# A change to a kernel

A Trainium2 kernel in Tile for eight cores. Each change is traced through the code before it is run; then its result is given, and at the end why.

## The inputs

From the reference program:

~~~python
kernel_name = 'mk_hybrid_d1_jaxref_r8_50ffb7'
~~~

The reference program's inputs, by name, type and shape, before any split over the cores:

~~~text
L0_attn_a_x: bfloat16 [16, 256, 128]
L0_attn_a_Wq: bfloat16 [128, 128]
L0_attn_a_Wk: bfloat16 [128, 128]
L0_attn_a_Wv: bfloat16 [128, 128]
L0_attn_a_Wo: bfloat16 [128, 128]
L0_attn_a_bo: bfloat16 [128]
L0_attn_a_rel_emb: bfloat16 [32, 16]
L0_attn_b_Wq: bfloat16 [128, 1024]
L0_attn_b_Wkv: bfloat16 [128, 2048]
L0_attn_b_Wout: bfloat16 [1024, 128]
L0_attn_b_bout: bfloat16 [128]
L0_ffn_gate_w: bfloat16 [16, 128]
L0_ffn_Wg: bfloat16 [16, 256, 128]
L0_ffn_Wu: bfloat16 [16, 256, 128]
L0_ffn_Wd: bfloat16 [16, 128, 256]
L0_ffn_Ws_g: bfloat16 [256, 128]
L0_ffn_Ws_u: bfloat16 [256, 128]
L0_ffn_Ws_d: bfloat16 [128, 256]
~~~

## The kernel

This version passes the check below.

~~~python
import math
from contextlib import nullcontext
import ml_dtypes
import numpy as np
import concourse.bass as bass
from concourse import mybir
from concourse.ap import AP
F32 = mybir.dt.float32
BF = mybir.dt.bfloat16
FH = mybir.dt.float16
FR = mybir.dt.float32r
U32 = mybir.dt.uint32
ACTF = mybir.ActivationFunctionType
OP = mybir.AluOpType
AX = mybir.AxisListType
PSUM = bass.MemoryType.PSUM
NEG = -1.0e30
ACTE = mybir.EngineType.Activation
def input_shard_spec():
    return {"L0_attn_a_x": (("core_a", "core_b", "hbm"), None, None)}
def _const_arrays():
    cols = {}
    parts = []
    pos = 0
    def put(name, a):
        nonlocal pos
        full = np.zeros((128, a.shape[1]), np.float32)
        full[: a.shape[0]] = a
        cols[name] = (pos, a.shape[1])
        parts.append(full)
        pos += a.shape[1]
    put("ident", np.eye(128, dtype=np.float32))
    put("rev", np.eye(128, dtype=np.float32)[::-1])
    split = pos
    p = np.arange(128)
    put("triu", (p[:, None] <= p[None, :]).astype(np.float32))
    e = np.arange(16)
    put("wmask", np.tile((e[None, None, :] == 4 * np.arange(4)[None, :, None] + (p // 32)[:, None, None]).reshape(128, 64), (1, 1)).astype(np.float32))
    put("slot", np.tile(np.repeat(np.arange(1, 33, dtype=np.float32), 16)[None, :], (128, 1)))
    pair = (p % 32) // 2
    inv = 1.0 / 10000.0 ** (np.arange(0, 32, 2, dtype=np.float64) / 32)
    ang = np.arange(256)[None, :] * inv[pair][:, None]
    put("cos", np.cos(ang))
    put("sin", np.sin(ang) * np.where(p % 2 == 0, -1.0, 1.0)[:, None])
    n = np.arange(384) - 127
    nn = np.maximum(n, 1).astype(np.float32)
    large = 16 + (np.log(nn / np.float32(16)).astype(np.float32) / np.float32(math.log(8.0)) * np.float32(16)).astype(np.int32)
    bucket = np.where(n < 16, np.maximum(n, 0), np.minimum(large, 31))
    oh = np.zeros((33, 384), np.float32)
    for m in range(384):
        if n[m] >= 0:
            oh[bucket[m], m] = 1.0
        else:
            oh[32, m] = NEG
    return np.concatenate(parts, axis=1).astype(ml_dtypes.bfloat16), cols, split, oh.astype(ml_dtypes.bfloat16)
def chain(*gens):
    for g in gens:
        yield from g
def drive(*streams):
    todo = [[t, n, g] for n, (t, g) in enumerate(streams)]
    while todo:
        cur = min(todo, key=lambda e: (e[0], e[1]))
        try:
            cur[0] += next(cur[2])
        except StopIteration:
            todo.remove(cur)
class Gen:
    def __init__(self, tc, ins, outs, pools):
        self.tc, self.nc, self.ins, self.outs = tc, tc.nc, ins, outs
        self.per, self.wk, self.sm, self.ps2, self.ps1 = pools
    def cst(self, name, rows=128):
        o, w = self.cols[name]
        return self.ct[0:rows, o : o + w]
    def setup(self):
        nc, per, ins = self.nc, self.per, self.ins
        arr, self.cols, cut, buck = _const_arrays()
        xb = per.tile([128, 4, 128], BF, name="xb")
        xs = ins["L0_attn_a_x"][:].rearrange("b (s p) d -> p b s d", p=128)
        self.ct = per.tile([128, arr.shape[1]], BF, name="ct")
        tab = nc.inline_tensor(arr, name="cst_tab")
        btab = nc.inline_tensor(buck, name="cst_bucket")
        bk = per.tile([33, 384], BF, name="bk")
        rel = per.tile([33, 16], BF, name="rel")
        nc.vector.memset(rel[:], 1.0)
        wa = per.tile([128, 4, 128], BF, name="wa")
        self.wa = wa
        nc.sync.dma_start(out=bk[:], in_=btab[:])
        nc.scalar.dma_start(out=rel[0:32, :], in_=ins["L0_attn_a_rel_emb"][:])
        nc.sync.dma_start(out=xb[:, 0:2, :], in_=xs[:, 0])
        nc.scalar.dma_start(out=self.ct[:, 0:cut], in_=tab[:, 0:cut])
        nc.scalar.dma_start(out=wa[:, 1, :], in_=ins["L0_attn_a_Wk"][:])
        nc.scalar.dma_start(out=wa[:, 0, :], in_=ins["L0_attn_a_Wq"][:])
        nc.scalar.dma_start(out=wa[:, 2, :], in_=ins["L0_attn_a_Wv"][:])
        self.xb = xb
        self.x = [per.tile([128, 2, 128], F32, name=f"x{b}") for b in range(2)]
        self.den = per.tile([128, 134], F32, name="den")
        self.ones = per.tile([128, 128], BF, name="ones")
        nc.vector.memset(self.ones[:], 1.0)
        self.warm = per.tile([128, 512], BF, name="warm")
        nc.vector.memset(self.warm[:], 1.0)
        self.mhalf = per.tile([128, 2], F32, name="mhalf")
        nc.vector.memset(self.mhalf[:], -0.5)
        self.onesf = per.tile([16, 128], F32, name="onesf")
        nc.vector.memset(self.onesf[:], 1.0)
        self.va = []
        for b in range(2):
            v = per.tile([128, 2, 16, 18], FH, name=f"va{b}")
            nc.vector.memset(v[:], 1.0)
            self.va.append(v)
        self.wkm = per.tile([128, 4, 128], BF, name="wkm")
        nc.vector.memset(self.wkm[:], 0.0)
        for k in range(4):
            nc.vector.tensor_copy(
                self.wkm[:, k].rearrange("p (g k e) -> p g k e", g=4, k=4)[:, :, k, :],
                wa[:, 1, :].rearrange("p (g k e) -> p g k e", g=4, k=4)[:, :, k, :],
            )
        pt = self.ps1.tile([128, 512], F32, name="pj")
        nc.tensor.matmul(pt[0:16, 0:384], lhsT=rel[:], rhs=bk[:], start=True, stop=True)
        tb = per.tile([16, 384], BF, name="tb")
        nc.scalar.copy(tb[:], pt[0:16, 0:384])
        wp = self.ps1.tile([128, 512], F32, name="pj")
        for _ in range(8):
            nc.tensor.matmul(wp[:], lhsT=self.ones[:], rhs=self.warm[:], start=True, stop=True)
        scr = nc.dram_tensor("toeplitz", [16, 384], BF)
        nc.sync.dma_start(out=scr[:], in_=tb[:])
        self.tp = per.tile([128, 16, 256], BF, name="tp")
        for k in range(4):
            nc.sync.dma_start(out=self.tp[:, k:16:4, :], in_=AP(scr, 384 * k, [[1, 128], [384 * 4, 4], [1, 256]]))
        nc.sync.dma_start(out=xb[:, 2:4, :], in_=xs[:, 1])
        nc.sync.dma_start(out=wa[:, 3, :], in_=ins["L0_attn_a_Wo"][:])
        bias = per.tile([1, 2, 128], BF, name="bias")
        nc.sync.dma_start(out=bias[:, 0, :], in_=ins["L0_attn_a_bo"][:].rearrange("(o d) -> o d", o=1))
        nc.sync.dma_start(out=bias[:, 1, :], in_=ins["L0_attn_b_bout"][:].rearrange("(o d) -> o d", o=1))
        self.bias = bias
        def transposed(name, src, rows, cols):
            t = per.tile([128, cols // 128, rows], BF, name=name)
            nc.sync.dma_start_transpose(out=t[:], in_=src)
            return t
        nc.sync.dma_start(out=self.ct[:, cut:], in_=tab[:, cut:])
        self.gwT = transposed("gwT", ins["L0_ffn_gate_w"][:], 16, 128)
        self.wsg = transposed("wsg", ins["L0_ffn_Ws_g"][:], 256, 128)
        self.wsu = transposed("wsu", ins["L0_ffn_Ws_u"][:], 256, 128)
        self.wg = transposed("wg", ins["L0_ffn_Wg"][:].rearrange("e f d -> (e f) d"), 4096, 128)
        self.wu = transposed("wu", ins["L0_ffn_Wu"][:].rearrange("e f d -> (e f) d"), 4096, 128)
        self.wsd = transposed("wsd", ins["L0_ffn_Ws_d"][:], 128, 256)
        self.wd = transposed("wd", ins["L0_ffn_Wd"][:].rearrange("e d f -> (e d) f"), 2048, 256)
        wq = per.tile([128, 1024], BF, name="wq")
        nc.sync.dma_start(out=wq[:], in_=ins["L0_attn_b_Wq"][:])
        wkv = per.tile([128, 2048], BF, name="wkv")
        nc.sync.dma_start(out=wkv[:], in_=ins["L0_attn_b_Wkv"][:])
        self.wo = per.tile([128, 8, 128], BF, name="wo")
        nc.sync.dma_start(out=self.wo[:], in_=ins["L0_attn_b_Wout"][:].rearrange("(c p) d -> p c d", p=128))
        self.wqk = (wq, wkv)
        self.wv = wkv
    def consts_a(self):
        nc, per = self.nc, self.per
        self.identf = per.tile([128, 128], F32, name="identf")
        nc.vector.tensor_copy(self.identf[:], self.cst("ident"))
    def consts_late(self):
        nc, per = self.nc, self.per
        self.woa = per.tile([128, 128], F32, name="woa")
        nc.gpsimd.tensor_copy(self.woa[:], self.wa[:, 3, :])
        self.identh = per.tile([128, 128], FH, name="identh")
        nc.gpsimd.tensor_copy(self.identh[:], self.cst("ident"))
        self.gwf = per.tile([128, 16], F32, name="gwf")
        self.mean = per.tile([128, 128], BF, name="mean")
        nc.gpsimd.memset(self.mean[:], 1.0 / 128)
    def gate_weights(self):
        nc = self.nc
        with self.tc.issue_after(self.mark):
            pt = self.ps1.tile([128, 512], F32, name="pj")
            nc.tensor.matmul(pt[:, 0:16], lhsT=self.mean[:], rhs=self.gwT[:, 0, :], start=True, stop=True)
        nc.vector.tensor_tensor(self.gwf[:], self.gwT[:, 0, :], pt[:, 0:16], OP.subtract)
    def rope_weights(self):
        nc, per = self.nc, self.per
        self.wrot = per.tile([128, 2, 3, 512], BF, name="wrot")
        for i, w in enumerate(self.wqk):
            w4 = w[:, 0:1024].rearrange("p (h v r two) -> p h v r two", h=16, v=2, two=2)
            o = self.wrot[:, i].rearrange("p v (h r two) -> p v h r two", h=16, two=2)
            nc.gpsimd.tensor_copy(o[:, 0], w4[:, :, 0])
            nc.gpsimd.tensor_copy(o[:, 1, :, :, 0], w4[:, :, 0, :, 1])
            nc.gpsimd.tensor_copy(o[:, 1, :, :, 1], w4[:, :, 0, :, 0])
            nc.gpsimd.tensor_copy(o[:, 2], w4[:, :, 1])
    def load_x(self, b):
        self.nc.vector.tensor_copy(self.x[b][:], self.xb[:, 2 * b : 2 * b + 2, :])
    def stats(self, b, mult=1.0):
        nc, sm = self.nc, self.sm
        x = self.x[b]
        st = sm.tile([128, 2, 6], F32, name="st")
        mv = sm.tile([128, 2, 2], F32, name="mv")
        for s in range(2):
            nc.vector.bn_stats(out=st[:, s, :], in_=x[:, s, :])
        for s in range(2):
            nc.vector.bn_aggr(out=mv[:, s, :], in_=st[:, s, :])
        ve = sm.tile([128, 2], F32, name="ve")
        nc.vector.tensor_scalar(ve[:], mv[:, :, 1], scalar1=1e-5, scalar2=mult, op0=OP.add, op1=OP.mult)
        rs = sm.tile([128, 2], F32, name="rs")
        nc.gpsimd.tensor_tensor(rs[:], ve[:], self.mhalf[:], OP.pow)
        return mv, rs
    def norm(self, b, dtype, mult=1.0, eng=None, st=None):
        nc, wk = self.nc, self.wk
        x = self.x[b]
        mv, rs = st or self.stats(b, mult)
        xn = wk.tile([128, 2, 128], dtype, name="xn" if dtype == F32 else "xnh")
        for s in range(2):
            (eng or nc.vector).tensor_scalar(xn[:, s, :], x[:, s, :], scalar1=mv[:, s, 0:1], scalar2=rs[:, s : s + 1], op0=OP.subtract, op1=OP.mult)
        return xn
    def flip(self, xn):
        pt = self.ps1.tile([128, 512], F32, name="pj")
        for s in range(2):
            self.nc.tensor.transpose(pt[:, s * 128 : s * 128 + 128], in_=xn[:, s, :], identity=self.identf[:])
        return pt[:, 0:256]
    def transpose_to(self, dst, srcs, copy, dtype=BF):
        pt = self.ps1.tile([128, 1024], dtype, name="pj")
        n = len(srcs) * 128
        for i, s in enumerate(srcs):
            self.nc.tensor.transpose(pt[:, i * 128 : i * 128 + 128], in_=s, identity=self.identh[:] if dtype == FH else self.cst("ident"))
        copy(dst, pt[:, 0:n])
    def row_max_neg(self, mx):
        nc = self.nc
        nm = self.sm.tile([128, 2, 16], BF, name="nm")
        nc.vector.tensor_scalar(nm[:], mx[:], scalar1=-1.0, scalar2=None, op0=OP.mult)
        pt = self.ps1.tile([128, 1024], BF, name="pj")
        for qt in range(2):
            nc.tensor.transpose(pt[0:16, qt * 128 : qt * 128 + 128], in_=nm[:, qt, :], identity=self.cst("ident"))
        o = self.wk.tile([128, 256], BF, name="nmT")
        nc.vector.memset(o[:], 0.0)
        nc.vector.tensor_copy(o[0:16, :], pt[0:16, 0:256])
        return o
    def pick(self, h):
        return self.cst("ident")[:, h : h + 1].to_broadcast([128, 128])
    def check(self, flag):
        nc, sm = self.nc, self.sm
        cl = self.wk.tile([128, 134], F32, name="cl", tag="den")
        nc.vector.tensor_scalar(cl[:, 0:64], self.den[:, 0:64], scalar1=1e-25, scalar2=1e3, op0=OP.max, op1=OP.min)
        nc.vector.tensor_scalar(cl[:, 64:134], self.den[:, 64:134], scalar1=1e-25, scalar2=1e25, op0=OP.max, op1=OP.min)
        nc.vector.tensor_tensor(cl[:], cl[:], self.den[:], OP.not_equal)
        bad = sm.tile([128, 1], BF, name="bad")
        nc.vector.tensor_reduce(out=bad[:], in_=cl[:], axis=AX.X, op=OP.max)
        pt = self.ps1.tile([128, 512], F32, name="pj")
        nc.tensor.matmul(pt[0:1, 0:1], lhsT=bad[:], rhs=self.ones[:, 0:1], start=True, stop=True)
        nc.vector.tensor_copy(flag, pt[0:1, 0:1])
    def bias_a(self, sc, h0, mark=None):
        nc = self.nc
        rev = self.cst("rev")
        with self.tc.issue_after(mark) if mark else nullcontext():
            for gg in range(2):
                h = h0 + 4 * gg
                nc.tensor.matmul(sc[:, gg, 0:256], lhsT=rev, rhs=self.tp[:, h, :], start=True, stop=False, skip_group_check=True)
                nc.tensor.matmul(sc[:, gg, 256:384], lhsT=rev, rhs=self.tp[:, h, 0:128], start=False, stop=False, skip_group_check=True)
    def attn_a(self, b, safe):
        nc, wk, sm = self.nc, self.wk, self.sm
        x, va = self.x[b], self.va[b]
        xT = self.flip(self.norm(b, F32, mult=8 ** 0.5))
        hi = wk.tile([128, 256], BF, name="hi")
        lo = wk.tile([128, 256], BF, name="lo")
        nc.scalar.copy(hi[:], xT)
        nc.vector.tensor_tensor(lo[:], xT, hi[:], OP.subtract)
        hl = (hi, lo)
        yield 3.5
        pq = self.ps1.tile([128, 512], F32, name="pj")
        for k in range(2):
            nc.tensor.matmul(pq[:, 0:256], lhsT=self.wa[:, 0, :], rhs=hl[k][:], start=k == 0, stop=k == 1)
        qT = wk.tile([128, 256], FR, name="qT")
        nc.vector.tensor_copy(qT[:], pq[:, 0:256])
        pk = self.ps2.tile([128, 4, 256], F32, name="sc")
        for t in range(4):
            for k in range(2):
                last = nc.tensor.matmul(pk[:, t, :], lhsT=self.wkm[:, t, :], rhs=hl[k][:], start=k == 0, stop=k == 1)
        self.mark = last.ins
        km = wk.tile([128, 4, 256], FR, name="km")
        for half in range(2):
            nc.scalar.copy(km[:, 2 * half : 2 * half + 2], pk[:, 2 * half : 2 * half + 2])
        yield 2.0
        rev = self.cst("rev")
        nmT = None
        if safe:
            mx = sm.tile([128, 2, 16], F32, name="mx")
            for qt in range(2):
                nk = 128 * (qt + 1)
                for k in range(4):
                    for gp in range(2):
                        sc = self.ps2.tile([128, 2, 512], F32, name="sc")
                        for gg in range(2):
                            g = 2 * gp + gg
                            h = 4 * g + k
                            for kt in range(qt + 1):
                                o = (qt - kt) * 128
                                nc.tensor.matmul(sc[:, gg, kt * 128 : kt * 128 + 128], lhsT=self.tp[:, h, o : o + 128], rhs=rev, start=True, stop=False, skip_group_check=True)
                                nc.tensor.matmul(sc[:, gg, kt * 128 : kt * 128 + 128], lhsT=qT[32 * g : 32 * g + 32, qt * 128 : qt * 128 + 128], rhs=km[32 * g : 32 * g + 32, k, kt * 128 : kt * 128 + 128], start=False, stop=True, skip_group_check=True)
                        h0 = 8 * gp + k
                        nc.vector.tensor_reduce(out=mx[:, qt, h0 : h0 + 5 : 4], in_=sc[:, :, 0:nk], axis=AX.X, op=OP.max)
            nmT = self.row_max_neg(mx)
        pT = wk.tile([128, 16, 384], FH, name="pTa", tag="pT")
        for k in range(4):
            for gp in range(2):
                sc = self.ps2.tile([128, 2, 512], F32, name="sc")
                h0 = 8 * gp + k
                if k == 0:
                    self.bias_a(sc, h0, self.mark)
                else:
                    self.bias_a(sc, h0)
                for gg in range(2):
                    h = h0 + 4 * gg
                    if safe:
                        nc.tensor.matmul(sc[:, gg, 0:256], lhsT=self.pick(h), rhs=nmT[:], start=False, stop=False, skip_group_check=True)
                        nc.tensor.matmul(sc[:, gg, 256:384], lhsT=self.pick(h), rhs=nmT[:, 128:256], start=False, stop=False, skip_group_check=True)
                for kt in range(2):
                    for gg in range(2):
                        r = 32 * (2 * gp + gg)
                        o = sc[:, gg, 0:256] if kt == 0 else sc[:, gg, 256:384]
                        last = nc.tensor.matmul(o, lhsT=km[r : r + 32, k, kt * 128 : kt * 128 + 128], rhs=qT[r : r + 32, kt * 128 : 256], start=False, stop=kt == 1, skip_group_check=True)
                nc.scalar.activation(pT[:, h0 : h0 + 5 : 4, :], sc[:, :, 0:384], ACTF.Exp)
                self.mark = last.ins
                if k == 0 and gp == 0:
                    pv = self.ps1.tile([128, 512], F32, name="pj")
                    for s in range(2):
                        for kk in range(2):
                            nc.tensor.matmul(pv[:, s * 128 : s * 128 + 128], lhsT=hl[kk][:, s * 128 : s * 128 + 128], rhs=self.wa[:, 2, :], start=kk == 0, stop=kk == 1)
                    pv4 = pv[:, 0:256].rearrange("p (s h e) -> p s h e", s=2, h=16)
                    nc.scalar.activation(va[:, :, :, 0:8], pv4, ACTF.Copy, scale=8 ** 0.25)
                    nc.vector.scalar_tensor_tensor(out=va[:, :, :, 8:16], in0=pv4, scalar=8 ** 0.25, in1=va[:, :, :, 0:8], op0=OP.mult, op1=OP.subtract)
                yield 0.9
        rl = self.den[:, b * 32 : b * 32 + 32].rearrange("p (q h o) -> p q h o", q=2, o=1)
        at = wk.tile([128, 2, 128], F32, name="at")
        for qt in range(2):
            av = self.ps1.tile([128, 512], F32, name="pj")
            for h in range(16):
                for kt in range(qt + 1):
                    o = qt * 128 if kt == 0 else 256
                    nc.tensor.matmul(av[:, h * 18 : h * 18 + 17], lhsT=pT[:, h, o : o + 128], rhs=va[:, kt, h, 0:17], start=kt == 0, stop=kt == qt, skip_group_check=True)
            av4 = av[:, 0:288].rearrange("p (h e) -> p h e", e=18)
            nc.vector.reciprocal(rl[:, qt], av4[:, :, 16:17])
            a4 = at[:, qt].rearrange("p (h e) -> p h e", e=8)
            nc.vector.tensor_reduce(out=a4, in_=av4[:, :, 0:16].rearrange("p h (k e) -> p h e k", k=2), axis=AX.X, op=OP.add)
            nc.vector.tensor_tensor(a4, a4, rl[:, qt].to_broadcast([128, 16, 8]), OP.mult)
            yield 0.9
        aTp = self.flip(at)
        aT = wk.tile([128, 256], F32, name="aT")
        nc.scalar.copy(aT[:], aTp)
        po = self.ps1.tile([128, 512], F32, name="pj")
        for s in range(2):
            nc.tensor.matmul(po[:, s * 128 : s * 128 + 128], lhsT=aT[:, s * 128 : s * 128 + 128], rhs=self.woa[:], start=True, stop=False)
            nc.tensor.matmul(po[:, s * 128 : s * 128 + 128], lhsT=self.ones[0:1, :], rhs=self.bias[:, 0, :], start=False, stop=True)
        nc.vector.tensor_tensor(x[:].rearrange("p s d -> p (s d)"), x[:].rearrange("p s d -> p (s d)"), po[:, 0:256], OP.add)
        yield 1.5
    def attn_b(self, b, safe, after=None):
        nc, wk, sm = self.nc, self.wk, self.sm
        x = self.x[b]
        xn = self.norm(b, FH)
        xt = wk.tile([128, 256], FH, name="xt")
        self.transpose_to(xt[:], [xn[:, s, :] for s in range(2)], nc.vector.tensor_copy, FH)
        yield 3.0
        o, _ = self.cols["cos"]
        cs = self.ct[:, o : o + 512]
        rot = wk.tile([128, 4, 2, 256], FH, name="rot")
        pas = wk.tile([128, 4, 2, 256], FH, name="pas")
        for t in range(4):
            sc = self.ps2.tile([128, 2, 512], F32, name="sc")
            for i in range(2):
                for v in range(2):
                    nc.tensor.matmul(sc[:, i, v * 256 : v * 256 + 256], lhsT=self.wrot[:, i, v, t * 128 : t * 128 + 128], rhs=xt[:], start=True, stop=True)
            tmp = wk.tile([128, 2, 512], FH, name="tmp")
            nc.vector.tensor_tensor(tmp[:], sc[:], cs.unsqueeze(1).to_broadcast([128, 2, 512]), OP.mult)
            nc.gpsimd.tensor_tensor(rot[:, t, :, :], tmp[:, :, 0:256], tmp[:, :, 256:512], OP.add)
            yield 1.2
            if t % 2 == 1:
                sc = self.ps2.tile([128, 2, 512], F32, name="sc")
                for tt in range(2):
                    for i in range(2):
                        t2 = t - 1 + tt
                        nc.tensor.matmul(sc[:, tt, i * 256 : i * 256 + 256], lhsT=self.wrot[:, i, 2, t2 * 128 : t2 * 128 + 128], rhs=xt[:], start=True, stop=True)
                nc.scalar.copy(pas[:, t - 1 : t + 1, :, :].rearrange("p t i q -> p t (i q)"), sc[:])
                yield 0.5
        vb = wk.tile([128, 2, 1024], FH, name="vb")
        def values(s):
            sc = self.ps2.tile([128, 2, 512], F32, name="sc")
            for c in range(2):
                nc.tensor.matmul(sc[:, c, :], lhsT=xt[:, s * 128 : s * 128 + 128], rhs=self.wv[:, 1024 + c * 512 : 1536 + c * 512], start=True, stop=True)
            (nc.scalar.copy if s == 0 else nc.vector.tensor_copy)(vb[:, s, :].rearrange("p (c n) -> p c n", c=2), sc[:])
        nmT = None
        if safe:
            mx = sm.tile([128, 2, 16], F32, name="mx")
            for qt in range(2):
                for hp in range(8):
                    sc = self.ps2.tile([128, 2, 512], F32, name="sc")
                    for hh in range(2):
                        h = 2 * hp + hh
                        t, r = h // 4, 32 * (h % 4)
                        for i, src in enumerate((rot, pas)):
                            nc.tensor.matmul(sc[:, hh, 0:256], lhsT=src[r : r + 32, t, 0, qt * 128 : qt * 128 + 128], rhs=src[r : r + 32, t, 1, :], start=i == 0, stop=i == 1, skip_group_check=True)
                    nc.vector.tensor_reduce(out=mx[:, qt, 2 * hp : 2 * hp + 2], in_=sc[:, :, 0:256], axis=AX.X, op=OP.max)
            nmT = self.row_max_neg(mx)
        pT = wk.tile([128, 16, 512], BF, name="pTb", tag="pT")
        for hp in range(8):
            sc = self.ps2.tile([128, 2, 512], F32, name="sc")
            for kt in range(2):
                for i, src in enumerate((pas, rot)):
                    for hh in range(2):
                        h = 2 * hp + hh
                        t, r = h // 4, 32 * (h % 4)
                        nc.tensor.matmul(sc[:, hh, kt * 256 : kt * 256 + 256], lhsT=src[r : r + 32, t, 1, kt * 128 : kt * 128 + 128], rhs=src[r : r + 32, t, 0, :], start=i == 0, stop=i == 1 and not safe, skip_group_check=True)
                if safe:
                    for hh in range(2):
                        nc.tensor.matmul(sc[:, hh, kt * 256 : kt * 256 + 256], lhsT=self.pick(2 * hp + hh), rhs=nmT[:], start=False, stop=True, skip_group_check=True)
            nc.scalar.activation(pT[:, 2 * hp : 2 * hp + 2, :], sc[:], ACTF.Exp, scale=0.125)
            if hp in (2, 5):
                values(hp // 3)
            yield 1.0
        att = wk.tile([128, 2, 1024], FH, name="att")
        aT = wk.tile([128, 8, 256], FH, name="aTb", tag="att")
        lp = self.ps1.tile([128, 512], F32, name="pj")
        rl = self.den[:, 64 + b * 32 : 96 + b * 32].rearrange("p (q h o) -> p q h o", q=2, o=1)
        for qt in range(2):
            for h in range(16):
                for kt in range(2):
                    nc.tensor.matmul(lp[:, qt * 16 + h : qt * 16 + h + 1], lhsT=pT[:, h, kt * 256 + qt * 128 : kt * 256 + qt * 128 + 128], rhs=self.ones[:, 0:1], start=kt == 0, stop=kt == 1, skip_group_check=True)
        nc.vector.reciprocal(rl[:].rearrange("p q h o -> p (q h o)"), lp[:, 0:32])
        if after:
            after()
        yield 1.0
        for qt in range(2):
            for c in range(2):
                av = self.ps1.tile([128, 512], F32, name="pj")
                for hh in range(8):
                    h = 8 * c + hh
                    for kt in range(2):
                        nc.tensor.matmul(av[:, hh * 64 : hh * 64 + 64], lhsT=pT[:, h, kt * 256 + qt * 128 : kt * 256 + qt * 128 + 128], rhs=vb[:, kt, h * 64 : h * 64 + 64], start=kt == 0, stop=kt == 1, skip_group_check=True)
                nc.vector.tensor_tensor(att[:, qt, c * 512 : c * 512 + 512].rearrange("p (h e) -> p h e", e=64), av[:].rearrange("p (h e) -> p h e", e=64), rl[:, qt, 8 * c : 8 * c + 8, :].to_broadcast([128, 8, 64]), OP.mult)
                yield 0.7
            self.transpose_to(aT[:, :, qt * 128 : qt * 128 + 128], [att[:, qt, c * 128 : c * 128 + 128] for c in range(8)], nc.scalar.copy, FH)
            yield 0.5
        po = self.ps1.tile([128, 2, 128], F32, name="pj")
        for s in range(2):
            for h in range(2):
                nc.tensor.matmul(po[64 * h : 64 * h + 64, s, :], lhsT=self.identf[:, s:128:2], rhs=x[:, h, :], start=True, stop=False, skip_group_check=True, tile_position=(0, 64 * h))
            for c in range(8):
                nc.tensor.matmul(po[:, s, :], lhsT=aT[:, c, s:256:2], rhs=self.wo[:, c, :], start=False, stop=False, skip_group_check=True)
            nc.tensor.matmul(po[:, s, :], lhsT=self.ones[0:1, :], rhs=self.bias[:, 1, :], start=False, stop=True, skip_group_check=True)
        nc.vector.tensor_copy(x[:], po[:])
        yield 1.5
    def ffn(self, b, n, safe, out=None):
        nc, wk, sm = self.nc, self.wk, self.sm
        x = self.x[b]
        pt = self.flip(x)
        xtf = wk.tile([128, 256], F32, name="xtf")
        nc.scalar.copy(xtf[:], pt)
        mv, rs = self.stats(b)
        pl = self.ps1.tile([128, 512], F32, name="pj")
        for s in range(2):
            nc.tensor.matmul(pl[:, s * 16 : s * 16 + 16], lhsT=xtf[:, s * 128 : s * 128 + 128], rhs=self.gwf[:], start=True, stop=True)
        lg = pl[:, 0:32].rearrange("p (s e) -> p s e", s=2)
        xn = self.norm(b, FH, st=(mv, rs), eng=nc.gpsimd)
        yield 2.0
        ex = sm.tile([128, 2, 16], F32, name="ex")
        if n is None:
            su = sm.tile([128, 2, 1], F32, name="su")
        else:
            k = 128 + 4 * n + 2 * b
            su = self.den[:, k : k + 2].unsqueeze(2)
        if safe:
            mx = sm.tile([128, 2, 1], F32, name="lmx")
            nc.vector.tensor_reduce(out=mx[:, :, 0], in_=lg, axis=AX.X, op=OP.max)
            nc.vector.tensor_tensor(ex[:], lg, mx[:].to_broadcast([128, 2, 16]), OP.subtract)
            lg = ex[:]
        for s in range(2):
            nc.scalar.activation(ex[:, s], lg[:, s], ACTF.Exp, scale=rs[:, s : s + 1], accum_out=su[:, s])
        if n is None:
            tiny = sm.tile([1, 1], F32, name="tiny")
            nc.scalar.activation(tiny[:], ex[0:1, 1, 0:1], ACTF.Gelu)
        rsu = sm.tile([128, 2, 1], F32, name="rsu")
        nc.vector.reciprocal(rsu[:], su[:])
        pr = sm.tile([128, 2, 16], F32, name="pr")
        nc.vector.tensor_tensor(pr[:], ex[:], rsu[:].to_broadcast([128, 2, 16]), OP.mult)
        prh = sm.tile([128, 2, 16], FH, name="prh")
        nc.gpsimd.tensor_copy(prh[:], pr[:])
        yield 1.5
        pt = self.ps1.tile([128, 512], F32, name="pj")
        for s in range(2):
            nc.tensor.transpose(pt[0:16, s * 128 : s * 128 + 128], in_=pr[:, s, :], identity=self.identf[:])
        vals = sm.tile([16, 32], F32, name="vals")
        cur = pt[0:16, 0:256]
        for r in range(4):
            v8 = vals[:, 8 * r : 8 * r + 8]
            nc.vector.max(out=v8, in_=cur)
            if r < 3:
                nxt = wk.tile([16, 256], F32, name=f"tk{r}", tag="tk")
                nc.vector.match_replace(out=nxt[:], in_to_replace=v8, in_values=cur, imm_value=-1.0)
                cur = nxt[:]
            yield 0.9
        dg = sm.tile([16, 16], F32, name="dg")
        nc.vector.tensor_scalar(dg[:], self.identf[0:16, 0:16], scalar1=vals[:, 31:32], scalar2=None, op0=OP.mult)
        pm = self.ps1.tile([128, 512], F32, name="pj")
        nc.tensor.matmul(pm[:, 0:16], lhsT=self.onesf[:], rhs=dg[:], start=True, stop=True)
        ms = sm.tile([128, 2, 16], BF, name="ms")
        nc.vector.tensor_tensor(ms[:], pr[:], pm[:, 0:16].unsqueeze(1).to_broadcast([128, 2, 16]), OP.is_ge)
        pp = self.ps1.tile([128, 512], F32, name="pj")
        nc.tensor.matmul(pp[:, 0:16], lhsT=self.cst("triu"), rhs=ms[:, 0, :], start=True, stop=True)
        nc.tensor.matmul(pp[:, 16:32], lhsT=self.ones[:], rhs=ms[:, 0, :], start=True, stop=False)
        nc.tensor.matmul(pp[:, 16:32], lhsT=self.cst("triu"), rhs=ms[:, 1, :], start=False, stop=True)
        ps = sm.tile([128, 2, 16], BF, name="ps")
        nc.vector.tensor_tensor(ps[:], pp[:, 0:32].rearrange("p (s e) -> p s e", s=2), ms[:], OP.mult)
        xt = wk.tile([128, 256], FH, name="xt")
        self.transpose_to(xt[:], [xn[:, s, :] for s in range(2)], nc.scalar.copy, FH)
        yield 2.0
        oh = wk.tile([128, 2, 16, 32], BF, name="oh")
        sl = self.cst("slot").rearrange("p (c e) -> p c e", e=16)
        for s in range(2):
            nc.vector.tensor_tensor(oh[:, s].rearrange("p e c -> p c e"), ps[:, s, :].unsqueeze(1).to_broadcast([128, 32, 16]), sl, OP.is_equal)
        pg = self.ps1.tile([128, 512], F32, name="pj")
        for s in range(2):
            nc.tensor.matmul(pg[:], lhsT=xn[:, s, :], rhs=oh[:, s].rearrange("p e c -> p (e c)"), start=s == 0, stop=s == 1)
        xg = wk.tile([128, 16, 32], FH, name="xg")
        nc.scalar.copy(xg[:].rearrange("p e c -> p (e c)"), pg[:])
        yield 2.0
        def pair(ws, rhs_of, n_e, name):
            a = self.ps1.tile([128, 512], F32, name="pj")
            u = self.ps1.tile([128, 512], F32, name="pj")
            for o, w in ((a, ws[0]), (u, ws[1])):
                for col, lhs, rhs, wd in rhs_of(w):
                    nc.tensor.matmul(o[:, col : col + wd], lhsT=lhs, rhs=rhs, start=True, stop=True)
            gl = wk.tile([128, 512], FH, name="gl")
            nc.scalar.activation(gl[:], a[:], ACTF.Gelu)
            return gl, u
        hs = wk.tile([128, 512], FH, name="hs")
        gl, u = pair((self.wsg, self.wsu), lambda w: [(f * 256, w[:, 0, f * 128 : f * 128 + 128], xt[:], 256) for f in range(2)], 0, "s")
        nc.vector.tensor_tensor(hs[:], gl[:], u[:], OP.mult)
        hT = wk.tile([128, 2, 512], FH, name="hT")
        for c in range(2):
            gl, u = pair((self.wg, self.wu), lambda w: [((e % 8) * 64 + f * 32, w[:, 0, e * 256 + f * 128 : e * 256 + f * 128 + 128], xg[:, e, :], 32) for e in range(8 * c, 8 * c + 8) for f in range(2)], 8, "r")
            nc.vector.tensor_tensor(hT[:, c, :], gl[:], u[:], OP.mult)
        yield 4.5
        oh5 = oh[:].rearrange("p s (g j) c -> p s g (j c)", j=4)
        pw = self.ps1.tile([128, 512], F32, name="pj")
        for g in range(4):
            for s in range(2):
                nc.tensor.matmul(pw[:, g * 16 : g * 16 + 16], lhsT=oh5[:, s, g], rhs=prh[:, s, :], start=s == 0, stop=s == 1)
        wm = sm.tile([128, 4, 16], F32, name="wm")
        nc.vector.tensor_tensor(wm[:].rearrange("p g e -> p (g e)"), pw[:, 0:64], self.cst("wmask"), OP.mult)
        iw = sm.tile([128, 4], F32, name="iw")
        nc.vector.tensor_reduce(out=iw[:], in_=wm[:], axis=AX.X, op=OP.add)
        ohT = wk.tile([128, 2, 4, 128], BF, name="ohT")
        self.transpose_to(ohT[:].rearrange("p s g n -> p (s g n)"), [oh5[:, s, g] for s in range(2) for g in range(4)], nc.scalar.copy)
        eo = wk.tile([128, 4, 128], FH, name="eo")
        for c in range(2):
            pe = self.ps1.tile([128, 2, 128], F32, name="pj")
            for gi in range(2):
                g = 2 * c + gi
                for f in range(2):
                    for j in range(4):
                        e = 4 * g + j
                        o = (e % 8) * 64 + f * 32
                        nc.tensor.matmul(pe[32 * j : 32 * j + 32, gi, :], lhsT=hT[:, c, o : o + 32], rhs=self.wd[:, f, e * 128 : e * 128 + 128], start=f == 0, stop=f == 1, skip_group_check=True, tile_position=(0, 32 * j))
            nc.vector.tensor_tensor(eo[:, 2 * c : 2 * c + 2, :], pe[:], iw[:, 2 * c : 2 * c + 2].unsqueeze(2).to_broadcast([128, 2, 128]), OP.mult)
        yield 2.0
        py = self.ps1.tile([128, 512], F32, name="pj")
        for s in range(2):
            o = py[:, s * 128 : s * 128 + 128]
            for f in range(2):
                nc.tensor.matmul(o, lhsT=hs[:, f * 256 + s * 128 : f * 256 + s * 128 + 128], rhs=self.wsd[:, f, :], start=f == 0, stop=False)
            for g in range(4):
                nc.tensor.matmul(o, lhsT=ohT[:, s, g, :], rhs=eo[:, g, :], start=False, stop=g == 3)
        dst = x[:].rearrange("p s d -> p (s d)") if out is None else out
        nc.vector.tensor_tensor(dst, x[:].rearrange("p s d -> p (s d)"), py[:, 0:256], OP.add)
        yield 1.5
def kernel(tc, ins, outs):
    nc = tc.nc
    with (
        tc.tile_pool(name="per", bufs=1) as per,
        tc.tile_pool(name="wk", bufs=2) as wk,
        tc.tile_pool(name="sm", bufs=4) as sm,
        tc.tile_pool(name="ps2", bufs=2, space=PSUM) as ps2,
        tc.tile_pool(name="ps1", bufs=4, space=PSUM) as ps1,
    ):
        g = Gen(tc, ins, outs, (per, wk, sm, ps2, ps1))
        mine = [per.tile([128, 256], BF, name=f"mine{b}") for b in range(2)]
        every = [per.tile([128, 8, 256], BF, name=f"every{b}") for b in range(2)]
        flag = per.tile([1, 1], mybir.dt.int32, name="flag")
        groups = [list(range(8))]
        o = outs[0][:].rearrange("(r b) (p s) d -> b p r (s d)", r=8, s=2)
        def gather(b):
            with tc.collective(replica_groups=groups, shared_outs=[every[b][:]], sems=1) as cc:
                (recv,) = cc.sems
                cc.remote_dma_broadcast_einops(every[b][:], mine[b][:], remote_sem=recv, repeat="R p f -> S p R f")
                cc.wait_inc(recv, 16, acquire=[every[b][:]])
            for k in range(2):
                (nc.sync, nc.scalar)[k].dma_start(out=o[b][:, 4 * k : 4 * k + 4], in_=every[b][:, 4 * k : 4 * k + 4])
        def first(b):
            yield from g.attn_a(b, False)
            if b == 0:
                g.gate_weights()
            yield from g.ffn(b, 0, False)
            if b == 0:
                g.rope_weights()
        def second(b):
            yield from g.attn_b(b, False, after=(lambda: g.check(flag[:])) if b == 1 else None)
            if b == 0:
                yield from g.ffn(0, 1, False, mine[0][:])
        with tc.manual_schedule(engines={mybir.EngineType.SP}):
            g.setup()
            g.consts_a()
            g.load_x(0)
            g.load_x(1)
            g.consts_late()
            drive((0.0, chain(first(0), second(0))), (9.0, chain(first(1), second(1))))
        bad = nc.values_load(flag[:], min_val=0, max_val=128)
        with tc.If(bad != 0):
            for b in range(2):
                g.load_x(b)
                drive((0.0, g.attn_a(b, True)))
                drive((0.0, g.ffn(b, 0, True)))
                drive((0.0, g.attn_b(b, True)))
            drive((0.0, g.ffn(0, 1, True, mine[0][:])))
        gather(0)
        drive((0.0, g.ffn(1, None, True, mine[1][:])))
        gather(1)
~~~

## The check

Each version is built for the chip and then run in the instruction-level simulator with its race detector on. The run must end, and the outputs must be finite and agree with the reference within bounds. A version can fail by a data race, a semaphore race, a deadlock, NaN or inf, wrong values, a read of memory that it has not written, or a refusal by the build. The simulator fills memory that was never written with NaN and refuses most reads of bytes that still belong to an earlier tile. Tile gives a tile its slot at its first write; tiles of one tag take their slots in the order in which the code first writes them, while other ready work may be reordered; a deadlock over slots is found when the kernel is built.

## Change 1, to the kernel above

~~~diff
--- before.py
+++ after.py
@@ -174,6 +174,10 @@
     def rope_weights(self):
         nc, per = self.nc, self.per
         self.wrot = per.tile([128, 2, 3, 512], BF, name="wrot")
+        with self.tc.issue_after(self.rs_mark):
+            self.rope_copies()
+    def rope_copies(self):
+        nc = self.nc
         for i, w in enumerate(self.wqk):
             w4 = w[:, 0:1024].rearrange("p (h v r two) -> p h v r two", h=16, v=2, two=2)
             o = self.wrot[:, i].rearrange("p v (h r two) -> p v h r two", h=16, two=2)
@@ -473,7 +477,7 @@
         pr = sm.tile([128, 2, 16], F32, name="pr")
         nc.vector.tensor_tensor(pr[:], ex[:], rsu[:].to_broadcast([128, 2, 16]), OP.mult)
         prh = sm.tile([128, 2, 16], FH, name="prh")
-        nc.gpsimd.tensor_copy(prh[:], pr[:])
+        self.rs_mark = nc.gpsimd.tensor_copy(prh[:], pr[:]).ins
         yield 1.5
         pt = self.ps1.tile([128, 512], F32, name="pj")
         for s in range(2):
@@ -602,7 +606,7 @@
             g.load_x(0)
             g.load_x(1)
             g.consts_late()
-            drive((0.0, chain(first(0), second(0))), (9.0, chain(first(1), second(1))))
+            drive((0.0, chain(first(0), second(0))), (10.0, chain(first(1), second(1))))
         bad = nc.values_load(flag[:], min_val=0, max_val=128)
         with tc.If(bad != 0):
             for b in range(2):
~~~

### Trace

1. The hunks in order.
 - `rope_weights`: the `wrot` tile call stays; the copies move to a new method `rope_copies`, called under `with self.tc.issue_after(self.rs_mark):`. The loop body is unchanged: three `nc.gpsimd.tensor_copy` per `i`, six in all, from `wq`/`wkv` into `wrot`.
 - `ffn`: `self.rs_mark = nc.gpsimd.tensor_copy(prh[:], pr[:]).ins` stores the instruction; operands are unchanged (tag `prh`, `sm`, bufs 4).
 - `kernel`: the second stream's start offset goes from 9.0 to 10.0, which alters the trace order of the two streams and so the order of first writes in shared tags such as `pj` and `sc`.

2. Is `rs_mark` set before it is read? `first(0)` runs `attn_a(0)`, `gate_weights()`, `ffn(0, 0, False)`, then `rope_weights()`. The `prh` line lies in `ffn` before `yield 1.5`, so stream 0 has set it. Stream 1 may overwrite it in its own `ffn(1, 0)` if that passes `prh` before stream 0 reaches `rope_weights`.

3. Clock values. `attn_a`: 3.5 + 2.0 + 8×0.9 + 2×0.9 + 1.5 = 16.0. `ffn` to `prh`: one yield of 2.0. The whole `ffn`: 2.0 + 1.5 + 4×0.9 + 2.0 + 2.0 + 4.5 + 2.0 + 1.5 = 19.1. Stream 0 reaches `rope_weights` at 35.1. Stream 1 starts at 10.0, ends `attn_a` at 26.0, and traces `prh` at 28.0. So at 35.1 `rs_mark` is the `prh` copy of `ffn(1, 0)`, already traced. With offset 9.0 that would have been 27.0, the same mark.

4. Can the edge close a cycle? Six Pool copies wait in order behind the Pool copy of `prh` for b=1. That copy needs `pr`, `ex`, `rsu`, `gwf` and `x[1]`, none of which needs `wrot`. Slots: could a tile needed by `ffn(1)` up to `prh` wait on a release by `attn_b(0)`, the reader of `wrot`? Everything up to `prh` of stream 1 is traced at 28.0 or before, while `attn_b(0)` starts at 35.1; its tiles are first written later in every tag. The mark's chain depends on earlier-traced instructions only, so the edge points backward in trace order. No cycle follows from it.

5. `issue_after` adds a NoSync edge on the mark's engine. The mark is on Pool and all six instructions are Pool, so every copy gets it. A NoSync edge carries no data; the data edges `wq`/`wkv` to copy and copy to `wrot` matmul remain tracked by Tile. `wrot` is written wholly: plane 0, both parities of plane 1, plane 2, for `i` 0 and 1. `attn_b(0)` reads it after the tracing at 35.1; `attn_b(1)` starts at 45.1.

6. Is `.ins` legal on a gpsimd copy's return? The code takes `last.ins` from `nc.tensor.matmul`, and `issue_after(self.mark)` accepts it. Pool `tensor_copy` is written explicitly to a concrete engine, so a wrapper of the same kind is expected; the builder's class is not printed.

7. Later rewrites of `rs_mark`: `ffn(0, 1)`, the If body's `ffn` calls and the tail each set it, but nothing reads it after 35.1. `rope_weights` runs once, so no edge crosses the If boundary.

8. Does the new offset order a shared tag badly? The real hazard is a tile held across a yield while the other stream takes slots. `pj` has 4 slots. Held over yields: `pt` in the top-k (`cur` at r=0 only, though `match_replace` at r=0 precedes the yield), and `lg` (`pl`) across 2.0. `lg` is read by the Exp after the yield. In `attn_a`, `xT` is consumed before the yield. Each of these has its readers dependent on earlier work.

9. `wk` tags with 2 slots: `xnh`, `xt`, `pT`, `tk`. `pTa(0)` starts at 5.5, `pTa(1)` at 15.5, `pTb(0)` after 35.1. `xnh`: `ffn(0)` at 16.0, `ffn(1)` at 26.0, `attn_b(0)` at 35.1 awaits release of `ffn(0)`'s, last read by `pg`. `xt`: `ffn(0)` at 23.1, `ffn(1)` at 33.1, `attn_b(0)` at 35.1 awaits `ffn(0)`'s shared matmuls, traced at 27.1. `attn_b(1)` at 45.1 awaits `ffn(1)`'s, traced by 37.1; its `xt` write precedes no earlier claimant. `tk` stays within one slot pair: `ffn(0)` 19.5 to 21.3, `ffn(1)` 29.5 to 31.3; no overlap.

10. `den` tag: `cl` only. `att` tag: `att(0)`, `aTb(0)`, `att(1)`, `aTb(1)`: `attn_b(0)` runs 35.1 to about 57.5; `attn_b(1)` from 45.1 reaches `att` about 16 later, at 61.9, after `aTb(0)`'s last reader. Clean.

11. Race outlook: semaphores are Tile's, and the remote part is untouched. Riskiest is the cross-stream mark, closed by its trace at 28.0 before 35.1 and by its lack of need for `wrot`. A pass is forecast.

Verdict before the run: it passes the check (chance of passing: 85 in 100).

### Result

The version passed the check.

## Why change 1 passed

A near version read memory that it had not written, or went out of bounds:

~~~text
concourse.bass_interp.WorkerFailure: Worker process crashed during simulation: 1 (exit code 1), 2 (exit code 1), 3 (exit code 1), 4 (exit code 1), 5 (exit code 1), 6 (exit code 1), 7 (exit code 1), 8 (exit code 1)
Worker 1 raised RuntimeError: Attempt to read data for sbuf tensor den_131 (id: 18) accessed memory that's partially uninitialized
(The other workers' errors are in this exception's `raised`, and on stderr.)
~~~

From that version to this one:

~~~diff
--- before.py
+++ after.py
@@ -607,5 +607,5 @@
             g.load_x(1)
             g.consts_late()
-            drive((0.0, chain(first(0), second(0))), (4.0, chain(first(1), second(1))))
+            drive((0.0, chain(first(0), second(0))), (10.0, chain(first(1), second(1))))
         bad = nc.values_load(flag[:], min_val=0, max_val=128)
         with tc.If(bad != 0):
~~~

The place most likely to break was the second `tensor_scalar` of `check`, which reads columns 64 to 133 of `den`. Columns 132 and 133 (`k = 128 + 4 * n + 2 * b` for n=1, b=0) come only from the Exp with `accum_out=su[:, s]` in `ffn(0, 1)`. That call is in the other stream, so only the clock in `drive` decides which is traced first.

- Stream 0: `attn_a` 16.0, `ffn` 19.1, `attn_b` 23.1 puts the start of `ffn(0, 1)` at 58.2. Its Exp follows one `yield 2.0`, at 60.2.
- Stream 1: `check` is called 16.8 into `attn_b(1)`, so at offset + 51.9.

Offset 10.0 gives 61.9, after 60.2. The starting kernel's 9.0 gives 60.9, also after. Offset 4.0 gives 55.9: the read is traced before the write, so there is no earlier write for it to wait on. That fits "sbuf tensor den_131 ... partially uninitialized". The message names no instruction; likely the reader is the `tensor_scalar` over `self.den[:, 64:134]`. Only the offset differs between the two versions.

The rule comes from the code and the message: Tile orders a read after the writes traced before it. The `rs_mark` edge is harmless, since its target is traced at 28.0 and does not need `wrot`.

On a chip. No chip run of this version is shown, and a pass in the simulator leaves that open.

The trace in hindsight. Steps 3 to 5 decided it: the mark traced at 28.0, before the copies at 35.1, with no dependence on `wrot`. The offset's real hazard was not reached: step 10 took the `den` tag as "`cl` only" and tested slots, not the columns of `self.den` that `check` reads.

Step 10, "35.1 to about 57.5": `attn_b(0)` ends at 58.2 (16.8 + 1.0 + 3.8 + 1.5 = 23.1).

Step 8, "Held over yields: `pt` in the top-k": the last reads of `pt`, by `max` and `match_replace` at r=0, are before the first `yield 0.9`, as its own parenthesis admits.

Step 1, "three `nc.gpsimd.tensor_copy` per `i`, six in all": the loop has four per `i` (plane 0, two parities of plane 1, plane 2), so eight in all, and the "six" of steps 4 and 5 is wrong too. All eight are Pool copies under the same `issue_after`, so the argument about the edge holds for them.

Step 6 rested on a guess about `.ins` on a Pool copy; the build's success settles it.

To carry over. When a stream offset changes in a hand-clocked interleave, recompute the trace time of every read in one stream of a buffer whose columns the other stream writes, because a read traced before its write does not wait for that write; Tile can only hold the write behind the read.
